# A change to a kernel

A Trainium2 kernel in raw Bass. Each change is traced through the code before it is run; then its result is given, and at the end why.

## The inputs

From the reference program:

~~~python
kernel_name = 'mk_seq_postln_d1_jaxref_r8_310f0e'
~~~

The reference program's inputs, by name, type and shape:

~~~text
L0_attn_x: float32 [16, 512, 128]
L0_attn_Wq: float32 [128, 128]
L0_attn_Wk: float32 [128, 128]
L0_attn_Wv: float32 [128, 128]
L0_attn_Wo: float32 [128, 128]
L0_attn_G1: float32 [128, 8]
L0_attn_G2: float32 [8, 128]
L0_attn_gamma: float32 [128]
L0_attn_beta: float32 [128]
L0_attn_theta: float32 [16, 1, 8]
L0_ffn_router_w: float32 [8, 128]
L0_ffn_rg: float32 [8, 128, 512]
L0_ffn_ru: float32 [8, 128, 512]
L0_ffn_rd: float32 [8, 512, 128]
L0_ffn_sg: float32 [128, 1024]
L0_ffn_su: float32 [128, 1024]
L0_ffn_sd: float32 [1024, 128]
~~~

## The kernel

This version passes the check below. Parts that the changes do not touch are left out, as marked.

~~~python
import concourse.bass as bass
from concourse import mybir
from contextlib import ExitStack
f32 = mybir.dt.float32
f32r = mybir.dt.float32r
bf16 = mybir.dt.bfloat16
i32 = mybir.dt.int32
u32 = mybir.dt.uint32
ALU = mybir.AluOpType
ACT = mybir.ActivationFunctionType
AX = mybir.AxisListType
P = 128
# ... lines 13 to 18 stand in the diff
SLOTS = E * CAP
CT = CAP // P
GROUPS = [(0, 4), (4, 4), (8, 2)]
EPS = 1e-5
EPS_RMS = 2.0 ** -23
FAR = 16384.0
# ... lines 25 to 31 stand in the diff
    ctx = ExitStack()
    with ctx:
        def sb(name, shape, dt=f32):
            return ctx.enter_context(nc.sbuf_tensor(name, shape, dt))
        def sem(name):
            return ctx.enter_context(nc.semaphore(name))
        xg_d = nc.dram_tensor("dispatched_rows", [SLOTS, D], f32, kind="Internal").ap()
        yd_d = nc.dram_tensor("expert_rows", [SLOTS + P, D], f32, kind="Internal").ap()
        x1_d = nc.dram_tensor("x1_rows", [B, P, NC * D], f32, kind="Internal").ap()
# ... lines 41 to 47 stand in the diff
        headmask = sb("headmask", [P, 2, 64])
        bits = sb("bits", [P, 3, 8])
        pairmask = sb("pairmask", [P, 3])
        iota8 = sb("iota8", [P, 2 * NC, 8])
        eoff = sb("eoff", [P, NC, 8])
# ... lines 53 to 60 left out
        rwt_s = sb("rwt_s", [P, E])
# ... lines 62 to 70 left out
        xb = sb("xb", [P, 2, NC, D])
        xhi = sb("xhi", [P, 2, S], f32r)
        xlo = sb("xlo", [P, 2, S], f32r)
        sq = sb("sq", [P, 2, S])
# ... lines 75 to 84 stand in the diff
        wv = sb("wv", [P, NC, D])
        s1 = sb("s1", [P, NC, D])
        x1 = sb("x1", [P, 2, NC, D])
        x1T = sb("x1T", [P, S])
# ... lines 89 to 94 left out
        rr = sb("rr", [P, 2, 2, NC])
        lg = sb("lg", [P, NC, 8])
        m8 = sb("m8", [P, NC, 8])
        ix8 = sb("ix8", [P, NC, 8], u32)
        ixf = sb("ixf", [P, 2, NC])
        oh = sb("oh", [P, 2 * NC, 8])
        mb = sb("mb", [P, NC, 8], bf16)
# ... lines 102 to 104 left out
        slotv = sb("slotv", [P, NC, 8])
        pick = sb("pick", [P, 2 * NC, 8])
        slotf = sb("slotf", [P, 2 * NC])
        gap = sb("gap", [P, NC])
        gapr = sb("gapr", [P, NC])
        tw = sb("tw", [P, NC])
# ... lines 111 to 114 left out
        we_hi = sb("we_hi", [P, 2, 2, FR], f32r)
        we_lo = sb("we_lo", [P, 2, 2, FR], f32r)
        ws_hi = sb("ws_hi", [P, 2, FS], f32r)
        ws_lo = sb("ws_lo", [P, 2, FS], f32r)
        sd_s = sb("sd_s", [P, FS // P, D])
        flat = lambda t: t[:].rearrange({4: "p a b c -> p (a b c)", 3: "p a b -> p (a b)", 5: "p a b c d -> p (a b c d)"}[len(t.shape)])
        xg = flat(QM)[:, 0:2 * CT * D].rearrange("p (e j d) -> p e j d", e=2, j=CT)
        ye = flat(VP)[:, 0:2 * CT * D].rearrange("p (e j d) -> p e j d", e=2, j=CT)
# ... lines 123 to 135 stand in the diff
        pe_qk = sem("qk_projected")
        pe_vg = sem("vg_projected")
        pe_kt = sem("k_by_token")
        pe_E = sem("energies")
        pe_S = sem("state_summed")
        pe_av = sem("attention_out")
# ... lines 142 to 154 stand in the diff
        sp_x1 = sem("x1_stored"); sp_rt = sem("route_stored"); x1_free = sem("x1_kept"); rt_free = sem("route_kept"); sp_woke = sem("sync_woke")
        e_ld = sem("expert_weights_loaded"); e_ldx = sem("expert_rows_loaded"); e_xT = sem("e_transposed"); e_gu = sem("e_gate_up"); e_dn = sem("e_down")
        e_hi = sem("e_xhi"); e_lo = sem("e_xlo"); e_silu = sem("e_silu"); e_h = sem("e_hidden"); e_y = sem("e_copied")
        e_w = sem("e_weights_split"); e_yst = sem("e_stored"); ye_free = sem("e_rows_kept"); s_ld = sem("shared_loaded"); s_w = sem("shared_split")
        m_ld = sem("m_loaded"); m_xT = sem("m_transposed"); m_hi = sem("m_xhi"); m_lo = sem("m_xlo"); m_gu = sem("m_gate_up")
        m_silu = sem("m_silu"); m_h = sem("m_hidden"); m_dn = sem("m_down"); m_g = sem("m_gathered"); m_z = sem("m_sums")
        m_bn = sem("m_stats"); m_ag = sem("m_moments"); m_ve = sem("m_variance_eps"); m_r = sem("m_rstd"); m_o = sem("m_normed")
        m_st = sem("m_stored"); m_woke_v = sem("m_vector_woke"); m_woke_g = sem("m_gpsimd_woke")
        def need(eng, s, value):
            if not isinstance(value, int) or value > 0:
                eng.wait_ge(s, value)
        def hold(eng, s, value, woke):
            if not isinstance(value, int) or value > 0:
                eng.wait_ge(s, value)
                eng.sem_inc(woke, 1)
        def last(n):
            return min(n, B - 1) if isinstance(n, int) else n
        def within(b, lo, hi):
            return not isinstance(b, int) or lo <= b <= hi
# ... lines 174 to 197 left out
        def _(sp):
# ... lines 199 to 264 left out
            def step(m, par):
# ... lines 266 to 271 left out
                if within(m, 1, B):
                    hold(sp, m_o, 4 * m, sp_woke)
                    hold(sp, m_st, 16 * (m - 1), sp_woke)
                    sp.dma_start(out_v[m - 1], x1[:, 1 - par]).then_inc(m_st, 16)
            stage3(sp, step)
            sp.wait_ge(m_st, 16 * B)
        @block.gpsimd
        def _(gp):
            g = nc.gpsimd
            g.memset(zeros[:], 0.0).then_inc(c_pool, 1)
            g.memset(ident[:], 0.0).then_inc(c_pool, 1)
            g.memset(causal[:], 1.0).then_inc(c_pool, 1)
            g.memset(before_f[:], 1.0).then_inc(c_pool, 1)
            g.memset(ones[:], 1.0).then_inc(c_pool, 1)
            g.memset(headmask[:], 1.0).then_inc(c_pool, 1)
            g.memset(bits[:], 1.0).then_inc(c_pool, 1)
            g.memset(minus_half[:], -0.5).then_inc(c_pool, 1)
            g.memset(seen[:], 0.0).then_inc(c_pool, 1)
            g.iota(iota8[:], [[0, 2 * NC], [1, 8]], base=0, channel_multiplier=0,
                   allow_small_or_imprecise_dtypes=True).then_inc(c_pool, 1)
            g.iota(eoff[:], [[0, NC], [CAP, 8]], base=0, channel_multiplier=0,
                   allow_small_or_imprecise_dtypes=True).then_inc(c_pool, 1)
            g.iota(pos_n[:], [[1, S]], base=0, channel_multiplier=0,
                   allow_small_or_imprecise_dtypes=True).then_inc(c_pool, 1)
# ... lines 296 to 303 stand in the diff
            g.affine_select(out=hm, in_=hm, compare_op=ALU.is_ge, fill=0.0, base=0,
                            pattern=[[0, 2], [-16, 8], [0, 8]], channel_multiplier=1).then_inc(c_pool, 1)
            for v in (0, 1):
                g.affine_select(out=bits[:, v, 0:4], in_=bits[:, v, 0:4], compare_op=ALU.is_ge, fill=0.0, base=-16 * v,
# ... lines 308 to 314 stand in the diff
                g.affine_select(out=bits[:, v, 0:4], in_=bits[:, v, 0:4], compare_op=ALU.is_ge, fill=0.0, base=15 + 16 * v,
                                pattern=[[32, 4]], channel_multiplier=-1).then_inc(c_pool, 1)
            g.affine_select(out=bits[:, 2], in_=bits[:, 2], compare_op=ALU.is_ge, fill=0.0, base=7,
                            pattern=[[16, 8]], channel_multiplier=-1).then_inc(c_pool, 1)
            g.memset(VP[:, 0], 0.0).then_inc(c_pool, 1)
            g.memset(VP[:, 1], 0.0).then_inc(c_pool, 1)
            xg_r = xg_d.rearrange("(e p j) d -> e p (j d)", e=E, p=P)
# ... lines 322 to 328 stand in the diff
                if within(b, 1, B):
                    need(gp, v_ve, 2 * b - 1)
# ... lines 331 to 337 stand in the diff
                if within(b, -1, 14):
                    by_pair(0)
                    by_pair(1)
                if within(b, 1, B):
                    need(gp, v_ve, 2 * b)
                    g.tensor_tensor(rr[:, 1 - par], vq[:], minus_half[:].rearrange("p (a c) -> p a c", a=2),
                                    ALU.pow).then_inc(g_r2, 1)
                if within(b, -1, 14):
                    need(gp, ld_x, 16 * (f + 1))
                    need(gp, v_ln, 8 * (f - 1))
                    g.tensor_tensor(xb[:, 1 - par], xin[:, 1 - par], bet[:].unsqueeze(1).broadcast_to([P, NC, D]),
                                    ALU.add).then_inc(g_xb, 1)
# ... lines 350 to 357 left out
            def split_shared(i):
                gp.wait_ge(s_ld, 64)
                g.tensor_copy(ws_hi[:, i], sraw[i]).then_inc(s_w, 1)
                gp.wait_ge(s_w, 2 * i + 1)
                g.tensor_tensor(ws_lo[:, i], sraw[i], ws_hi[:, i].bitcast(f32), ALU.subtract).then_inc(s_w, 1)
            def step(e, par):
                for i in (0, 1):
# ... lines 365 to 367 left out
                    g.tensor_tensor(we_lo[:, par, i], wraw[:, par, i], we_hi[:, par, i].bitcast(f32),
                                    ALU.subtract).then_inc(e_w, 1)
# ... lines 370 to 372 left out
            gp.wait_ge(e_yst, 16 * E)
            def step(m, par):
# ... lines 375 to 382 left out
                if within(m, 1, B):
                    need(gp, m_ve, m)
                    g.tensor_tensor(rs[:], ve[:], minus_half[:, 0:NC], ALU.pow).then_inc(m_r, 1)
            stage3(gp, step)
        @block.scalar
        def _(act):
            a = nc.scalar
            act.wait_ge(c_pool, 1)
# ... lines 391 to 401 stand in the diff
                a.activation(oT[:, par, P * c:P * (c + 1)], OB[:, P * c:P * (c + 1)], ACT.Copy).then_inc(a_out, 1)
            def values(f, par, i):
                need(act, pe_vg, 2 * f + i + 1)
                need(act, pe_av, 4 * (f - 1))
                for c in (0, 1):
                    src = PB[i][:, 256 * c:256 * c + D].rearrange("p (j i d) -> p j i d", j=4, i=4)
                    a.activation(vp_view(par, 2 * i + c), src, ACT.Copy).then_inc(a_v, 1)
                need(act, v_y, f - 1)
                src = PB[i][:].rearrange("p (c n) -> p c n", c=2)[:, :, D:2 * D]
                dst = th[:, par].rearrange("p (c n) -> p c n", c=NC)[:, 2 * i:2 * i + 2]
                a.activation(dst, src, ACT.Tanh, scale=0.5).then_inc(a_th, 1)
            def step(b, par):
                f, fp = b + 1, 1 - par
                front = within(b, -1, 14)
                if within(b, 1, B):
                    copy_out(b - 1, 3, 1 - par)
                if front:
# ... lines 419 to 430 stand in the diff
                if within(b, 0, B - 1):
                    copy_out(b, 1, par)
                if front:
                    silu(f, fp, 3)
                    values(f, fp, 0)
                    values(f, fp, 1)
# ... lines 437 to 451 stand in the diff
            stage1(act, step)
            def step(e, par):
                def split(k, kp):
                    for i, (t0, n) in enumerate(GROUPS):
# ... lines 456 to 458 left out
                        a.activation(xgT_hi[:, kp, P * t0:P * (t0 + n)], PB[(3 * kp + i) % 2][:, 0:P * n],
                                     ACT.Copy).then_inc(e_hi, 1)
                def group(n):
                    for f in range(4):
# ... lines 463 to 466 left out
                        a.activation(sq[:, f % 2, 0:w], EB[f % 2][:, 0:w], ACT.Silu).then_inc(e_silu, 1)
                def rows(n):
# ... lines 469 to 472 left out
                    a.activation(ye[:, par, t0:t0 + cnt], (OB, SBK)[(n + par) % 2][:, 0:P * cnt].rearrange("p (t d) -> p t d", t=cnt),
                                 ACT.Copy).then_inc(e_y, 1)
# ... lines 475 to 485 left out
            def step(m, par):
                def split(k, kp):
                    need(act, m_xT, k + 1)
                    need(act, m_gu, 8 * (k - 1))
                    a.activation(xhi[:, kp], PB[kp][:], ACT.Copy).then_inc(m_hi, 1)
                if isinstance(m, int) and m == 0:
                    split(0, 0)
                if within(m, 0, B - 1):
                    for f in range(8):
                        need(act, m_gu, 8 * m + f + 1)
                        need(act, m_h, 8 * m + f - 1)
                        a.activation(sq[:, f % 2], EB[f % 2][:], ACT.Silu).then_inc(m_silu, 1)
                        if f == 5 and within(m, 0, B - 2):
                            split(m + 1, 1 - par)
            stage3(act, step)
        @block.vector
# ... lines 502 to 513 stand in the diff
            link(v.tensor_scalar(phase[:, 0:1], pairmask[:, 2:3], 0.25, None, ALU.mult))
            link(v.tensor_scalar(phase[:, 1:2], pairmask[:, 2:3], 1.5707963267948966, None, ALU.mult))
            dve.wait_ge(ld_w, 9 * 16)
            link(v.tensor_scalar(table[:, 0], pos_n[:], theta_s[:, 0:1], None, ALU.mult))
            link(v.tensor_scalar(table[:, 1], pos_n[:], theta_s[:, 1:2], None, ALU.mult))
            link(v.tensor_scalar(turns, table[:], 0.15915494309189535, phase[:, 0:1], ALU.mult, ALU.add))
            link(v.tensor_scalar(turns, turns, MAGIC, None, ALU.add))
            link(v.tensor_scalar(turns, turns, MAGIC, None, ALU.subtract))
# ... lines 522 to 529 left out
            link(v.tensor_copy(wvg_hi[:], sq[:, 1, 0:2 * D]))
            link(v.tensor_tensor(wvg_lo[:], sq[:, 1, 0:2 * D], wvg_hi[:].bitcast(f32), ALU.subtract))
            def turn(f, fp, i):
                dst = (QT, KT)[i // 2][:, fp, i % 2]
                need(dve, a_silu, 4 * f + i + 1)
                if i == 0 and isinstance(f, int) and f == 0:
                    dve.wait_ge(c_sin, 1)
                need(dve, pe_av, 4 * (f - 1))
                if i < 2:
# ... lines 539 to 555 stand in the diff
                hold(dve, s_bn, 4 * n + 4, woke)
                for c in range(NC):
                    v.bn_aggr(dst[:, c], st[:, c]).then_inc(s_ag, 1)
                need(dve, s_ag, 4 * n + 4)
            def step(b, par):
                f, fp = b + 1, 1 - par
                front, core = within(b, -1, 14), within(b, 0, B - 1)
                back, route = within(b, 1, B), within(b, 2, B + 1)
                R = 9 * (b - 2)
                if core:
                    mask(b, par, 0)
                if front:
# ... lines 568 to 589 stand in the diff
                    turn(f, fp, 0)
                if back:
                    need(dve, pe_wo, b)
                    need(dve, a_th, 2 * b)
                    v.scalar_tensor_tensor(y2[:].rearrange("p c d -> p (c d)"), th[:, 1 - par], 1.0, PB[0][:], ALU.add,
                                           ALU.mult).then_inc(v_y, 1)
                    need(dve, v_y, b)
                    moments(y2, mv, 2 * (b - 1), v_bn, v_ag, v_woke)
# ... lines 598 to 603 stand in the diff
                    turn(f, fp, 3)
                if back:
                    for c in range(NC):
                        v.scalar_tensor_tensor(wv[:, c], y2[:, c], mv[:, c, 0:1], gam[:], ALU.subtract,
                                               ALU.mult).then_inc(v_ln, 1)
# ... lines 609 to 611 left out
                    for c in range(NC):
                        v.scalar_tensor_tensor(s1[:, c], wv[:, c], rs[:, c:c + 1], xb[:, 1 - par, c], ALU.mult,
                                               ALU.add).then_inc(v_ln, 1)
                    need(dve, v_ln, 8 * b)
                    moments(s1, mv2, 2 * (b - 1) + 1, v_bn, v_ag, v_woke)
                    v.tensor_scalar(vq[:, 0], mv2[:, :, 1], EPS, None, ALU.add).then_inc(v_M2, 1)
# ... lines 618 to 620 left out
                    v.tensor_tensor(vq[:, 1], vq[:, 1], mv2[:, :, 1], ALU.mult).then_inc(v_M2, 1)
                    need(dve, v_M2, 3 * (b - 1) + 3)
                    v.tensor_scalar(vq[:, 1], vq[:, 1], EPS_RMS, None, ALU.add).then_inc(v_ve, 1)
                if core:
# ... lines 625 to 644 stand in the diff
                    v.tensor_scalar(wts[:, par, 0:NC], tw[:], 0.5, 0.5, ALU.mult, ALU.add).then_inc(v_P, 1)
                    v.tensor_scalar(wts[:, par, NC:2 * NC], tw[:], -0.5, 0.5, ALU.mult, ALU.add).then_inc(v_wts, 1)
                if back:
                    need(dve, g_r2, b)
                    need(dve, x1_free, b)
                    need(dve, g_sc, P * (b - 1))
# ... lines 651 to 658 stand in the diff
                    for i, (t0, n) in enumerate(GROUPS):
                        need(dve, e_hi, 3 * k + i + 1)
                        if i == 0:
                            need(dve, e_gu, 12 * (k - 1))
                        cols = slice(P * t0, P * (t0 + n))
                        v.tensor_tensor(xgT_lo[:, kp, cols], PB[(3 * kp + i) % 2][:, 0:P * n],
                                        xgT_hi[:, kp, cols].bitcast(f32), ALU.subtract).then_inc(e_lo, 1)
                def group(n):
                    hp = (n + par) % 2
                    for f in range(4):
# ... lines 669 to 673 left out
                        v.tensor_tensor(he[:, hp, f, 0:w], sq[:, f % 2, 0:w], EB[2 + f % 2][:, 0:w],
                                        ALU.mult).then_inc(e_h, 1)
# ... lines 676 to 683 left out
            def step(m, par):
                def split(k, kp):
                    need(dve, m_hi, k + 1)
                    need(dve, m_gu, 8 * (k - 1))
                    v.tensor_tensor(xlo[:, kp], PB[kp][:], xhi[:, kp].bitcast(f32), ALU.subtract).then_inc(m_lo, 1)
# ... lines 689 to 714 left out
                if comb:
                    need(dve, m_z, 9 * (m - 1) + 8)
                    need(dve, m_dn, m)
                    v.tensor_tensor(y2[:].rearrange("p c d -> p (c d)"), s1[:].rearrange("p c d -> p (c d)"),
                                    (OB, SBK)[q][:], ALU.add).then_inc(m_z, 1)
                    need(dve, m_z, 9 * m)
                    moments(y2, mv, m - 1, m_bn, m_ag, m_woke_v)
                    v.tensor_scalar(ve[:], mv[:, :, 1], EPS, None, ALU.add).then_inc(m_ve, 1)
# ... lines 723 to 728 left out
                if comb:
                    need(dve, m_r, m)
                    need(dve, m_st, 16 * (m - 2))
                    for c in range(NC):
                        v.tensor_scalar(x1[:, q, c], y2[:, c], mv[:, c, 0:1], rs[:, c:c + 1], ALU.subtract,
                                        ALU.mult).then_inc(m_o, 1)
# ... lines 735 to 738 left out
        def _(pe):
            t = nc.tensor
            pe.wait_ge(ld_w, 9 * 16)
            t.matmul(PB[0][:, 0:D], g1t_s[:], g2_s[:], start=True, stop=True).then_inc(c_g, 1)
            pe.wait_ge(c_pool, 13)
            def three(dst, w_hi, w_lo, x_hi, x_lo):
                t.matmul(dst, w_hi, x_hi, start=True, stop=False)
# ... lines 746 to 763 stand in the diff
                f, fp = b + 1, 1 - par
                front, core = within(b, -1, 14), within(b, 0, B - 1)
# ... lines 766 to 846 stand in the diff
                        for c in (0, 1):
                            tok = slice(P * (2 * i + c), P * (2 * i + c + 1))
# ... lines 849 to 870 stand in the diff
                    for k in (1, 2, 3):
# ... lines 872 to 895 stand in the diff
                def turn_rows(k, kp):
                    need(pe, e_ldx, 16 * (k + 1))
                    for i, (t0, n) in enumerate(GROUPS):
                        bank = (3 * kp + i) % 2
                        need(pe, e_lo, 3 * k + i - 1)
                        for c in range(n):
                            ins = t.transpose(PB[bank][:, P * c:P * (c + 1)], xg[:, kp, t0 + c], ident[:])
                        ins.then_inc(e_xT, 1)
                def gate_up(n):
# ... lines 905 to 909 left out
                    for f in range(4):
                        need(pe, e_h, 12 * e + 4 * n + f - 1)
                        ff = slice(P * f, P * (f + 1))
                        for gu in (0, 1):
                            ins = three(EB[2 * gu + f % 2][:, 0:w], we_hi[:, par, gu, ff], we_lo[:, par, gu, ff],
                                        xgT_hi[:, par, cols], xgT_lo[:, par, cols])
                        ins.then_inc(e_gu, 1)
                def down(n):
# ... lines 918 to 920 left out
                    for c in range(GROUPS[n][1]):
                        for f in range(4):
                            ins = t.matmul((OB, SBK)[hp][:, P * c:P * (c + 1)], he[:, hp, f, P * c:P * (c + 1)],
# ... lines 924 to 937 left out
            def step(m, par):
                def turn_rows(k, kp):
                    need(pe, m_ld, 48 * (k + 1))
                    need(pe, m_lo, k - 1)
                    for c in range(NC):
                        ins = t.transpose(PB[kp][:, P * c:P * (c + 1)], xin[:, kp, c], ident[:])
                    ins.then_inc(m_xT, 1)
                def down(k, kp):
                    need(pe, m_h, 8 * (k + 1))
                    need(pe, m_z, 9 * (k - 1))
                    for c in range(NC):
                        for f in range(8):
                            ins = t.matmul((OB, SBK)[kp][:, P * c:P * (c + 1)], hs[kp][:, f, P * c:P * (c + 1)],
# ... lines 951 to 954 left out
                if within(m, 0, B - 1):
                    need(pe, m_lo, m + 1)
                    need(pe, m_hi, m + 1)
                    for f in range(8):
                        need(pe, m_h, 8 * m + f - 1)
                        ff = slice(P * f, P * (f + 1))
                        for gu in (0, 1):
                            ins = three(EB[2 * gu + f % 2][:], ws_hi[:, gu, ff], ws_lo[:, gu, ff], xhi[:, par], xlo[:, par])
# ... lines 963 to 993 left out
~~~

## The check

Each version is built for the chip and then run in the instruction-level simulator with its race detector on. The run must end, and the outputs must be finite and agree with the reference within bounds. A version can fail by a data race, a semaphore race, a deadlock, NaN or inf, wrong values, a read of memory that it has not written, or a refusal by the build. The simulator fills memory that was never written with NaN and refuses most reads of bytes that still belong to an earlier tile. The race detector takes semaphore waits and drains, with what follows from them, as order. Queue order serves between TensorE's matmuls and transposes, except in the row-tile case below; on another engine it does not order a compute instruction's write after an earlier compute instruction's read, whatever the distance. It also counts as data races, when nothing orders them, two engines on one PSUM bank and 32-partition quadrant, reads included; two matmuls from different row tiles of one tiling mode into one bank and quadrant; and two Pool instructions in which different Q7 cores both read or both write the same 16 partitions, the cores being counted from each operand's start partition. A wait on an engine's compute instruction covers its earlier compute instructions. Most reads of SBUF or PSUM bytes last written under another tensor's name are refused, padding included.

## Change 1, to the kernel above

~~~diff
--- before.py
+++ after.py
@@ -13,6 +13,8 @@
 D = 128
 B, S = 16, 512
 NC = S // P
+T = 64
+NS = S // T - 1
 H, HD = 16, 8
 E, FR, FS = 8, 512, 1024
 CAP = int(1.25 * B * S / E)
@@ -25,7 +27,6 @@
 TWO_PI = [6.28125, 0.0019350051879882812, 3.01991598e-07]
 MAGIC = 12582912.0
 PI_IN = 3.1415925
-GP = {"KA": 0}
 def build(nc, x, wqk, wvg, g1t, g2, wo, gamma, beta, theta, rwt, rg, ru, rd, sg, su, sd, out):
     x_v = x.rearrange("b (c p) d -> b p c d", p=P)
     out_v = out.rearrange("b (c p) d -> b p c d", p=P)
@@ -41,7 +42,7 @@
         slot_d = nc.dram_tensor("slots", [B, P, 2 * NC], i32, kind="Internal").ap()
         weight_d = nc.dram_tensor("weights", [B, P, 2 * NC], f32, kind="Internal").ap()
         ident = sb("ident", [P, P])
-        causal = sb("causal", [P, P])
+        causal = sb("causal", [P, T])
         before = sb("before", [P, P], bf16)
         before_f = sb("before_f", [P, P])
         ones = sb("ones", [P, P], bf16)
@@ -75,10 +76,10 @@
         QT = sb("QT", [P, 2, 2, S])
         KT = sb("KT", [P, 2, 2, S])
         QM = sb("QM", [P, 2, 2, 2, S])
-        Kt = sb("Kt", [P, 2, 3, 256])
+        Kt = sb("Kt", [P, 2, NC, 256])
         VP = sb("VP", [P, 2, NC, 512])
-        EM = sb("EM", [P, 2, 4, 512])
-        SM = sb("SM", [P, 2, 128])
+        EM = sb("EM", [P, 2, 4, 256])
+        SM = sb("SM", [P, 8, 128])
         oT = sb("oT", [P, 2, S])
         th = sb("th", [P, 2, S])
         y2 = sb("y2", [P, NC, D])
@@ -123,13 +124,14 @@
         wraw = flat(QT).rearrange("p (e g n) -> p e g n", e=2, g=2)
         wd = flat(KT)[:, 0:2 * FR].rearrange("p (e f d) -> p e f d", e=2, f=FR // P)
         sraw = [flat(Kt)[:, 0:FS], flat(KT)[:, 2 * FR:2 * FR + FS]]
-        he = EM
+        he = sb("he", [P, 2, FR // P, S])
         hs = [flat(QM).rearrange("p (f n) -> p f n", n=S), flat(VP).rearrange("p (f n) -> p f n", n=S)]
         ge = flat(QT).rearrange("p (m k c d) -> p m k c d", m=2, k=2, c=NC)
         slot3 = sb("slot3", [P, 2, 2 * NC], i32)
         wts3 = sb("wts3", [P, 2, 2 * NC])
-        banks = [ctx.enter_context(nc.psum_tensor(f"bank{i}", [P, 512], f32)) for i in range(8)]
-        EB, PB, OB, SBK = banks[0:4], banks[4:6], banks[6], banks[7]
+        EB4 = ctx.enter_context(nc.psum_tensor("energy_banks", [P, 4, 512], f32))
+        banks = [ctx.enter_context(nc.psum_tensor(f"bank{i}", [P, 512], f32)) for i in range(4)]
+        EB, PB, OB, SBK = [EB4[:, q] for q in range(4)], banks[0:2], banks[2], banks[3]
         ld_w = sem("weights_loaded"); ld_x = sem("x_loaded"); c_pool = sem("pool_constants")
         c_dve = sem("dve_constants"); c_sin = sem("table_ready"); c_g = sem("g1g2_product"); c_warm = sem("act_table_warm")
         pe_xT = sem("x_transposed")
@@ -142,13 +144,13 @@
         pe_wo = sem("wo_projected")
         pe_x1T = sem("x1_transposed")
         pe_lg = sem("logits")
-        pe_pos = sem("positions")
+        pe_woke = sem("tensor_woke"); pe_pos = sem("positions")
         a_xhi = sem("xhi_ready"); a_silu = sem("silu_ready"); a_v = sem("v_ready"); a_th = sem("gate_ready")
         a_kt = sem("kt_ready"); a_out = sem("out_copied"); a_x1T = sem("x1T_ready"); a_tw = sem("route_tanh")
         v_xlo = sem("xlo_ready"); v_qk = sem("qk_turned"); v_mask = sem("energies_masked"); v_S = sem("state_masked")
         v_y = sem("gated"); v_bn = sem("stats"); v_ag = sem("moments"); v_ve = sem("variance_eps"); v_ln = sem("ln_steps")
         v_x1 = sem("x1_ready"); v_lg = sem("logits_copied"); v_rt = sem("route_steps"); v_M = sem("choices_ready")
-        v_gap = sem("gap_ready"); v_slot = sem("slots_ready"); v_wts = sem("weights_ready"); v_woke = sem("vector_woke")
+        v_gap = sem("gap_ready"); v_slot = sem("slots_ready"); v_pos = sem("positions_read"); v_wts = sem("weights_ready"); v_woke = sem("vector_woke")
         v_M2 = sem("mean_square_steps"); v_P = sem("slot_steps")
         g_qm = sem("q_by_pair"); g_xb = sem("x_beta"); g_r1 = sem("rstd1"); g_r2 = sem("rstd2"); g_woke = sem("gpsimd_woke")
         g_sc = sem("rows_dispatched")
@@ -296,8 +298,11 @@
             gp.wait_ge(c_pool, 12)
             g.affine_select(out=ident[:], in_=ident[:], compare_op=ALU.not_equal, fill=1.0, base=0,
                             pattern=[[-1, P]], channel_multiplier=1).then_inc(c_pool, 1)
-            g.affine_select(out=causal[:], in_=causal[:], compare_op=ALU.is_ge, fill=0.0, base=0,
-                            pattern=[[1, P]], channel_multiplier=-1).then_inc(c_pool, 1)
+            for n, rows in ((13, slice(0, T)), (14, slice(T, P))):
+                gp.wait_ge(c_pool, n)
+                g.affine_select(out=causal[rows], in_=causal[rows], compare_op=ALU.is_ge, fill=0.0, base=0,
+                                pattern=[[1, T]], channel_multiplier=-1).then_inc(c_pool, 1)
+            gp.wait_ge(c_pool, 15)
             g.affine_select(out=before_f[:], in_=before_f[:], compare_op=ALU.is_gt, fill=0.0, base=0,
                             pattern=[[1, P]], channel_multiplier=-1).then_inc(c_pool, 1)
             hm = headmask[:].rearrange("p t (h j) -> p t h j", h=8)
@@ -308,7 +313,7 @@
                                 pattern=[[-32, 4]], channel_multiplier=1).then_inc(c_pool, 1)
             g.affine_select(out=bits[:, 2], in_=bits[:, 2], compare_op=ALU.is_ge, fill=0.0, base=0,
                             pattern=[[-16, 8]], channel_multiplier=1).then_inc(c_pool, 1)
-            gp.wait_ge(c_pool, 19)
+            gp.wait_ge(c_pool, 20)
             g.affine_select(out=hm, in_=hm, compare_op=ALU.is_ge, fill=0.0, base=15,
                             pattern=[[0, 2], [16, 8], [0, 8]], channel_multiplier=-1).then_inc(c_pool, 1)
             for v in (0, 1):
@@ -322,7 +327,7 @@
             for e in range(E):
                 gp.dma_start(xg_r[e], zeros[:]).then_inc(g_sc, 16)
             gp.wait_ge(c_dve, 2)
-            gp.wait_ge(c_pool, 25)
+            gp.wait_ge(c_pool, 26)
             gp.wait_ge(ld_w, 9 * 16)
             def step(b, par):
                 f = b + 1
@@ -331,7 +336,7 @@
                     g.tensor_tensor(rs[:], ve[:], minus_half[:, 0:NC], ALU.pow).then_inc(g_r1, 1)
                 def by_pair(t):
                     hold(gp, v_qk, 4 * f + t + 1, g_woke)
-                    hold(gp, pe_E, 16 * (f - 1), g_woke)
+                    hold(gp, pe_E, 8 * (f - 1), g_woke)
                     for v in (0, 1):
                         g.tensor_scalar(QM[:, 1 - par, t, v], QT[:, 1 - par, t], pairmask[:, v:v + 1], None,
                                         ALU.mult).then_inc(g_qm, 1)
@@ -391,11 +396,11 @@
             a.activation(warm[:], zeros[:, 0:1], ACT.Silu).then_inc(c_warm, 1)
             act.wait_ge(c_dve, 15)
             a.activation(table[:], table[:], ACT.Sin).then_inc(c_sin, 1)
-            act.wait_ge(c_pool, 25)
+            act.wait_ge(c_pool, 26)
             def silu(f, par, i):
                 need(act, pe_qk, 4 * f + i + 1)
                 need(act, v_qk, 4 * f + i - 1)
-                a.activation(sq[:, i % 2], PB[(1, 1, 0, 1)[i]][:], ACT.Silu).then_inc(a_silu, 1)
+                a.activation(sq[:, i % 2], PB[i % 2][:], ACT.Silu).then_inc(a_silu, 1)
             def copy_out(b, c, par):
                 need(act, pe_av, 4 * b + c + 1)
                 need(act, pe_wo, b - 1)
@@ -419,12 +424,13 @@
                     need(act, pe_xT, f + 1)
                     need(act, pe_vg, 2 * f)
                     a.activation(xhi[:, 0], PB[0][:], ACT.Copy).then_inc(a_xhi, 1)
+                if within(b, 2, B + 1):
+                    need(act, pe_x1T, b - 1)
+                    a.activation(x1T[:], PB[1][:], ACT.Copy).then_inc(a_x1T, 1)
+                if front:
                     silu(f, fp, 0)
                 if within(b, 0, B - 1):
                     copy_out(b, 0, par)
-                if within(b, 2, B + 1):
-                    need(act, v_gap, b - 1)
-                    a.activation(tw[:], gapr[:], ACT.Tanh, scale=0.5).then_inc(a_tw, 1)
                 if front:
                     silu(f, fp, 1)
                     silu(f, fp, 2)
@@ -437,15 +443,14 @@
                 if within(b, 0, B - 1):
                     copy_out(b, 2, par)
                 if front:
-                    for i, n in ((0, 2), (1, 1)):
+                    for i in (0, 1):
                         need(act, pe_kt, 2 * f + i + 1)
-                        need(act, pe_S, 3 * (f - 1))
-                        a.activation(Kt[:, fp, 2 * i:2 * i + n], PB[i][:, 0:256 * n].rearrange("p (c n) -> p c n", c=n),
+                        need(act, pe_S, NS * (f - 1))
+                        a.activation(Kt[:, fp, 2 * i:2 * i + 2], PB[i][:].rearrange("p (c n) -> p c n", c=2),
                                      ACT.Copy).then_inc(a_kt, 1)
-                if within(b, 1, B):
-                    need(act, pe_x1T, b)
-                    need(act, pe_lg, b - 1)
-                    a.activation(x1T[:], PB[0][:], ACT.Copy).then_inc(a_x1T, 1)
+                if within(b, 2, B + 1):
+                    need(act, v_gap, b - 1)
+                    a.activation(tw[:], gapr[:], ACT.Tanh, scale=0.5).then_inc(a_tw, 1)
             def vp_view(par, c):
                 v = VP[:, par, c]
                 return bass.AP(tensor=v.tensor, offset=v.offset, ap=[list(v.ap[0]), [128, 4], [40, 4], [1, 8]])
@@ -502,12 +507,13 @@
         def _(dve):
             v = nc.vector
             n_c = [0]
+            dve.sem_inc(v_pos, 2)
             turns = QM[:, 0, 0]
             def link(ins):
                 n_c[0] += 1
                 ins.then_inc(c_dve, 1)
                 dve.wait_ge(c_dve, n_c[0])
-            dve.wait_ge(c_pool, 23)
+            dve.wait_ge(c_pool, 24)
             link(v.tensor_reduce(pairmask[:, 0:2], bits[:, 0:2, 0:4], AX.X, ALU.add))
             link(v.tensor_reduce(pairmask[:, 2:3], bits[:, 2:3], AX.X, ALU.add))
             link(v.tensor_copy(before[:], before_f[:]))
@@ -539,17 +545,18 @@
                     need(dve, g_qm, 4 * (f - 2) + 2 * (i + 1))
                 v.tensor_tensor(dst, sq[:, i % 2], table[:, i % 2], ALU.mult).then_inc(v_qk, 1)
             def mask(b, par, c):
-                for q in range(4):
-                    need(dve, pe_E, 16 * b + 4 * c + q + 1)
+                for i in (0, 1):
+                    need(dve, pe_E, 8 * b + 2 * c + i + 1)
                     need(dve, pe_av, 4 * b + c - 1)
-                    v.tensor_tensor(EM[:, c % 2, q].rearrange("p (h n) -> p h n", h=4),
-                                    EB[q][:].rearrange("p (h n) -> p h n", h=4),
-                                    causal[:].unsqueeze(1).broadcast_to([P, 4, P]), ALU.mult).then_inc(v_mask, 1)
-                if c < 3:
-                    need(dve, pe_S, 3 * b + c + 1)
-                    need(dve, pe_av, 4 * b + c)
-                    v.tensor_tensor(SM[:, c % 2], SBK[:, 0:128], headmask[:].rearrange("p t n -> p (t n)"),
-                                    ALU.mult).then_inc(v_S, 1)
+                    v.tensor_tensor(EM[:, c % 2, 2 * i:2 * i + 2].rearrange("p q (h n) -> p q h n", h=4),
+                                    EB4[:, 2 * i:2 * i + 2, 0:4 * T].rearrange("p q (h n) -> p q h n", h=4),
+                                    causal[:].unsqueeze(1).unsqueeze(1).broadcast_to([P, 2, 4, T]), ALU.mult).then_inc(v_mask, 1)
+                    k = 2 * c + i
+                    if k < NS:
+                        need(dve, pe_S, NS * b + k + 1)
+                        need(dve, pe_av, 4 * (b - 1) + (k + 1) // 2 + 1)
+                        v.tensor_tensor(SM[:, k], SBK[:, 0:128], headmask[:].rearrange("p t n -> p (t n)"),
+                                        ALU.mult).then_inc(v_S, 1)
             def moments(src, dst, n, s_bn, s_ag, woke):
                 for c in range(NC):
                     v.bn_stats(st[:, c], src[:, c]).then_inc(s_bn, 1)
@@ -568,22 +575,6 @@
                     need(dve, a_xhi, f + 1)
                     need(dve, pe_vg, 2 * f)
                     v.tensor_tensor(xlo[:, 0], PB[0][:], xhi[:, 0].bitcast(f32), ALU.subtract).then_inc(v_xlo, 1)
-                if route:
-                    hold(dve, v_lg, b - 1, v_woke)
-                    for c in range(NC):
-                        v.max(m8[:, c], lg[:, c]).then_inc(v_rt, 1)
-                    hold(dve, v_rt, R + 4, v_woke)
-                    for c in range(NC):
-                        v.max_index(ix8[:, c], m8[:, c], lg[:, c]).then_inc(v_rt, 1)
-                    v.tensor_tensor(gap[:], m8[:, :, 0], m8[:, :, 1], ALU.subtract).then_inc(v_rt, 1)
-                    need(dve, v_rt, R + 9)
-                    v.tensor_tensor(gapr[:], gap[:], rr[:, par, 1], ALU.mult).then_inc(v_gap, 1)
-                    v.tensor_copy(ixf[:].rearrange("p k c -> p c k"), ix8[:, :, 0:2]).then_inc(v_M, 1)
-                    need(dve, v_M, 6 * (b - 2) + 1)
-                    v.tensor_tensor(oh[:], iota8[:], ixf[:].rearrange("p k c -> p (k c)").unsqueeze(2).broadcast_to([P, 2 * NC, 8]),
-                                    ALU.is_equal).then_inc(v_M, 1)
-                    need(dve, v_M, 6 * (b - 2) + 2)
-                    v.tensor_tensor(mb[:], oh[:, 0:NC], oh[:, NC:2 * NC], ALU.add).then_inc(v_M, 1)
                 if core:
                     mask(b, par, 1)
                 if front:
@@ -598,6 +589,24 @@
                     v.tensor_scalar(ve[:], mv[:, :, 1], 4 * EPS, None, ALU.add).then_inc(v_ve, 1)
                 if core:
                     mask(b, par, 2)
+                if route:
+                    need(dve, pe_lg, b - 1)
+                    v.tensor_copy(lg[:].rearrange("p c e -> p (c e)"), PB[1][:, 0:8 * NC]).then_inc(v_lg, 1)
+                    hold(dve, v_lg, b - 1, v_woke)
+                    for c in range(NC):
+                        v.max(m8[:, c], lg[:, c]).then_inc(v_rt, 1)
+                    hold(dve, v_rt, R + 4, v_woke)
+                    for c in range(NC):
+                        v.max_index(ix8[:, c], m8[:, c], lg[:, c]).then_inc(v_rt, 1)
+                    v.tensor_tensor(gap[:], m8[:, :, 0], m8[:, :, 1], ALU.subtract).then_inc(v_rt, 1)
+                    need(dve, v_rt, R + 9)
+                    v.tensor_tensor(gapr[:], gap[:], rr[:, par, 1], ALU.mult).then_inc(v_gap, 1)
+                    v.tensor_copy(ixf[:].rearrange("p k c -> p c k"), ix8[:, :, 0:2]).then_inc(v_M, 1)
+                    need(dve, v_M, 6 * (b - 2) + 1)
+                    v.tensor_tensor(oh[:], iota8[:], ixf[:].rearrange("p k c -> p (k c)").unsqueeze(2).broadcast_to([P, 2 * NC, 8]),
+                                    ALU.is_equal).then_inc(v_M, 1)
+                    need(dve, v_M, 6 * (b - 2) + 2)
+                    v.tensor_tensor(mb[:], oh[:, 0:NC], oh[:, NC:2 * NC], ALU.add).then_inc(v_M, 1)
                 if front:
                     turn(f, fp, 1)
                     turn(f, fp, 2)
@@ -625,20 +634,21 @@
                     mask(b, par, 3)
                 if route:
                     need(dve, pe_pos, b - 1)
-                    posb = PB[1][:, 64:64 + 8 * NC].rearrange("p (c e) -> p c e", c=NC)
+                    posb = SBK[:, P:P + 8 * NC].rearrange("p (c e) -> p c e", c=NC)
                     v.tensor_scalar(over[:], posb, float(CAP), FAR, ALU.is_ge, ALU.mult).then_inc(v_P, 1)
-                    v.tensor_tensor(slotv[:], posb, eoff[:], ALU.add).then_inc(v_P, 1)
+                    v.tensor_tensor(slotv[:], posb, eoff[:], ALU.add).then_inc(v_pos, 1)
                     v.tensor_reduce(seen_f[:], mb[:].rearrange("p c e -> p e c"), AX.X, ALU.add).then_inc(v_P, 1)
-                    need(dve, v_P, 6 * (b - 2) + 3)
+                    need(dve, v_P, 5 * (b - 2) + 2)
+                    need(dve, v_pos, b + 1)
                     v.tensor_tensor(slotv[:], slotv[:], over[:], ALU.add).then_inc(v_P, 1)
                     v.tensor_tensor(seen[:], seen[:], seen_f[:], ALU.add).then_inc(v_M, 1)
-                    need(dve, v_P, 6 * (b - 2) + 4)
+                    need(dve, v_P, 5 * (b - 2) + 3)
                     for k in (0, 1):
                         v.tensor_tensor(pick[:, NC * k:NC * (k + 1)], oh[:, NC * k:NC * (k + 1)], slotv[:],
                                         ALU.mult).then_inc(v_M, 1)
                     need(dve, v_M, 6 * (b - 2) + 6)
                     v.tensor_reduce(slotf[:], pick[:], AX.X, ALU.add).then_inc(v_P, 1)
-                    need(dve, v_P, 6 * (b - 2) + 5)
+                    need(dve, v_P, 5 * (b - 2) + 4)
                     need(dve, rt_free, b - 1)
                     v.tensor_scalar(slot[:, par], slotf[:], float(SLOTS), None, ALU.min).then_inc(v_slot, 1)
                     need(dve, a_tw, b - 1)
@@ -651,8 +661,6 @@
                     for c in range(NC):
                         v.tensor_scalar(x1[:, 1 - par, c], s1[:, c], mv2[:, c, 0:1], rr[:, 1 - par, 0, c:c + 1],
                                         ALU.subtract, ALU.mult).then_inc(v_x1, 1)
-                    need(dve, pe_lg, b)
-                    v.tensor_copy(lg[:].rearrange("p c e -> p (c e)"), PB[1][:, 0:8 * NC]).then_inc(v_lg, 1)
             stage1(dve, step)
             def step(e, par):
                 def split(k, kp):
@@ -746,18 +754,18 @@
                 t.matmul(dst, w_hi, x_lo, start=False, stop=False)
                 return t.matmul(dst, w_lo, x_hi, start=False, stop=True)
             def project(f, i):
-                bank = (1, 1, 0, 1)[i]
+                bank = i % 2
                 if i == 0:
                     need(pe, a_xhi, f + 1)
                     need(pe, v_xlo, f + 1)
-                    need(pe, v_lg, f - 2)
-                    need(pe, a_kt, 2 * f)
                 elif i == 1:
+                    need(pe, a_x1T, f - 2)
+                elif i == 2:
                     need(pe, a_silu, 4 * f + 1)
-                elif i == 2:
                     need(pe, v_y, f - 1)
                 else:
                     need(pe, a_silu, 4 * f + 2)
+                    need(pe, v_lg, f - 2)
                 cols = slice(P * i, P * (i + 1))
                 three(PB[bank][:], wqk_hi[:, cols], wqk_lo[:, cols], xhi[:, 0], xlo[:, 0]).then_inc(pe_qk, 1)
             def step(b, par):
@@ -766,81 +774,101 @@
                 back, route = within(b, 1, B), within(b, 2, B + 1)
                 if isinstance(b, int) and b == -1:
                     pe.wait_ge(c_dve, 20)
-                def energies(c):
-                    tok = slice(P * c, P * (c + 1))
-                    if c == 0:
+                def energies(c, i):
+                    if c == 0 and i == 0:
                         need(pe, v_qk, 4 * b + 4)
                         need(pe, g_qm, 4 * b + 4)
-                    for q in range(4):
-                        need(pe, v_mask, 16 * b + 4 * c + q - 3)
+                    need(pe, v_mask, 8 * b + 2 * c + i - 1)
+                    for q in (2 * i, 2 * i + 1):
                         rows = slice(32 * q, 32 * q + 32)
                         for half in (0, 1):
-                            ins = t.matmul(EB[q][:, 256 * half:256 * half + 256], KT[rows, par, half, tok],
-                                           QM[rows, par, half, :, tok], start=True, stop=True)
-                        ins.then_inc(pe_E, 1)
-                def state(c):
-                    if c == 0:
+                            for s in (0, 1):
+                                tok = slice(P * c + T * s, P * c + T * (s + 1))
+                                ins = t.matmul(EB4[T * s:T * (s + 1), q, 2 * T * half:2 * T * (half + 1)],
+                                               KT[rows, par, half, tok], QM[rows, par, half, :, tok], start=True, stop=True)
+                    ins.then_inc(pe_E, 1)
+                    k = 2 * c + i
+                    if k == NS:
+                        return
+                    if k == 0:
                         need(pe, a_kt, 2 * b + 2)
                         need(pe, a_v, 4 * b + 4)
-                        need(pe, v_S, 3 * b)
-                    else:
-                        need(pe, v_S, 3 * b + c)
+                        need(pe, v_pos, b)
+                    need(pe, v_S, NS * b + k)
+                    tok = slice(T * i, T * (i + 1))
                     for half in (0, 1):
-                        ins = t.matmul(SBK[:, 64 * half:64 * half + 64], Kt[:, par, c, P * half:P * half + P],
-                                       v_rows(par, c, half), start=(c == 0 and half == 0), stop=True,
+                        ins = t.matmul(SBK[:, T * half:T * half + T], Kt[tok, par, c, P * half:P * half + P],
+                                       v_rows(par, c, half, tok), start=(k == 0 and half == 0), stop=True,
                                        skip_group_check=True)
                     ins.then_inc(pe_S, 1)
                 def attend(b, par, c):
-                    tok = slice(P * c, P * (c + 1))
                     need(pe, a_out, 4 * b + c)
-                    need(pe, a_v, 4 * b + 4)
-                    if c > 0:
-                        need(pe, v_S, 3 * b + c)
+                    need(pe, v_S, NS * b + 2 * c)
+                    hold(pe, v_mask, 8 * b + 2 * c + 2, pe_woke)
+                    for s in (0, 1):
+                        tok = slice(P * c + T * s, P * c + T * (s + 1))
+                        keys = slice(T * s, T * (s + 1))
+                        k = 2 * c + s
                         for half in (0, 1):
-                            t.matmul(OB[64 * half:64 * half + 64, tok], SM[:, (c - 1) % 2, 64 * half:64 * half + 64],
-                                     QT[:, par, half, tok], start=True, stop=False)
-                    need(pe, v_mask, 16 * b + 4 * c + 4)
-                    for i in range(4):
-                        for j in range(4):
-                            h = 4 * j + i
-                            half, q, pair = h // 8, (h % 8) // 2, h % 2
-                            e0 = 256 * half + P * pair
-                            ins = t.matmul(OB[32 * j:32 * j + 32, tok], VP[:, par, c, 32 * h:32 * h + 32],
-                                           EM[:, c % 2, q, e0:e0 + P], start=(c == 0 and i == 0), stop=(i == 3))
+                            if k > 0:
+                                t.matmul(OB[T * half:T * half + T, tok], SM[:, k - 1, T * half:T * half + T],
+                                         QT[:, par, half, tok], start=True, stop=False)
+                        for i in range(4):
+                            for j in range(4):
+                                h = 4 * j + i
+                                half, q, pair = h // 8, (h % 8) // 2, h % 2
+                                e0 = 2 * T * half + T * pair
+                                ins = t.matmul(OB[32 * j:32 * j + 32, tok], VP[keys, par, c, 32 * h:32 * h + 32],
+                                               EM[keys, c % 2, q, e0:e0 + T], start=(k == 0 and i == 0), stop=(i == 3))
                     ins.then_inc(pe_av, 1)
+                def chunk(c):
+                    energies(c, 0)
+                    energies(c, 1)
                 if core:
-                    energies(0)
-                    state(0)
+                    chunk(0)
                 if within(b, 1, B):
                     attend(b - 1, 1 - par, 3)
                 if front:
                     need(pe, ld_x, 16 * (f + 1))
-                    need(pe, a_x1T, f - 2)
                     need(pe, a_kt, 2 * f)
                     for c in range(NC):
                         ins = t.transpose(PB[0][:, P * c:P * (c + 1)], xin[:, fp, c], ident[:])
                     ins.then_inc(pe_xT, 1)
+                if route:
+                    need(pe, v_x1, 4 * (b - 1))
+                    need(pe, a_kt, 2 * last(b) + 2)
+                    if isinstance(b, int):
+                        need(pe, v_lg, b - 2)
+                    for c in range(NC):
+                        ins = t.transpose(PB[1][:, P * c:P * (c + 1)], x1[:, par, c], ident[:])
+                    ins.then_inc(pe_x1T, 1)
+                if front:
                     project(f, 0)
                 if core:
-                    energies(1)
-                    state(1)
+                    chunk(1)
                     attend(b, par, 0)
+                if front:
+                    project(f, 1)
                 if back:
                     need(pe, a_out, 4 * b)
-                    need(pe, a_xhi, last(b + 1) + 1)
-                    need(pe, v_xlo, last(b + 1) + 1)
+                    need(pe, a_silu, 4 * last(b + 1) + 1)
+                    if isinstance(b, int):
+                        need(pe, v_y, b - 1)
                     for c in range(NC):
                         ins = t.matmul(PB[0][:, P * c:P * (c + 1)], oT[:, 1 - par, P * c:P * (c + 1)], wo_s[:],
                                        start=True, stop=True)
                     ins.then_inc(pe_wo, 1)
-                if front:
-                    project(f, 1)
+                if route:
+                    need(pe, a_x1T, b - 1)
+                    need(pe, a_silu, 4 * last(b + 1) + 2)
+                    for c in range(NC):
+                        ins = t.matmul(PB[1][:, 8 * c:8 * c + 8], x1T[:, P * c:P * (c + 1)], rwt_s[:], start=True, stop=True)
+                    ins.then_inc(pe_lg, 1)
+                if core:
+                    chunk(2)
+                    attend(b, par, 1)
+                if front:
                     project(f, 2)
-                if core:
-                    energies(2)
-                    state(2)
-                    attend(b, par, 1)
-                if front:
                     project(f, 3)
                     for i in (0, 1):
                         need(pe, a_silu, 4 * f + 3 + i)
@@ -849,22 +877,22 @@
                             ins = three_r(PB[i][:, 256 * c:256 * c + 256], tok)
                         ins.then_inc(pe_vg, 1)
                 if core:
-                    energies(3)
+                    chunk(3)
                     attend(b, par, 2)
                 if front:
                     need(pe, v_qk, 4 * f + 4)
-                    for i, n in ((0, 2), (1, 1)):
+                    for i in (0, 1):
                         need(pe, a_v, 4 * f + 2 * i + 2)
                         need(pe, a_th, 2 * f + i + 1)
-                        for c in range(n):
+                        for c in (0, 1):
                             for half in (0, 1):
                                 ins = t.transpose(PB[i][:, 256 * c + P * half:256 * c + P * half + P],
                                                   KT[:, fp, half, P * (2 * i + c):P * (2 * i + c + 1)], ident[:])
                         ins.then_inc(pe_kt, 1)
                 if route:
                     need(pe, v_M, 6 * (b - 2) + 3)
-                    need(pe, a_kt, 2 * last(b + 1) + 2)
-                    o = PB[1][:, 64:64 + 8 * NC]
+                    need(pe, v_S, NS * (last(b) + 1))
+                    o = SBK[:, P:P + 8 * NC]
                     t.matmul(o.rearrange("p (c e) -> p c e", c=NC), ones[:], seen[:].unsqueeze(1).broadcast_to([P, NC, 8]),
                              start=True, stop=False)
                     mf = mb[:].rearrange("p c e -> p (c e)")
@@ -872,24 +900,12 @@
                         t.matmul(o[:, 8 * k:8 * NC], ones[:], mf[:, 0:8 * (NC - k)], start=False, stop=False,
                                  skip_group_check=True)
                     t.matmul(o, before[:], mf, start=False, stop=True).then_inc(pe_pos, 1)
-                if back:
-                    need(pe, v_x1, 4 * b)
-                    need(pe, a_kt, 2 * last(b + 1) + 1)
-                    for c in range(NC):
-                        ins = t.transpose(PB[0][:, P * c:P * (c + 1)], x1[:, 1 - par, c], ident[:])
-                    ins.then_inc(pe_x1T, 1)
-                    need(pe, a_x1T, b)
-                    need(pe, a_kt, 2 * last(b + 1) + 2)
-                    need(pe, v_P, 6 * (b - 2) + 2)
-                    for c in range(NC):
-                        ins = t.matmul(PB[1][:, 8 * c:8 * c + 8], x1T[:, P * c:P * (c + 1)], rwt_s[:], start=True, stop=True)
-                    ins.then_inc(pe_lg, 1)
             def three_r(dst, tok):
                 t.matmul(dst, xhi[:, 0, tok], wvg_hi[:], start=True, stop=False)
                 t.matmul(dst, xhi[:, 0, tok], wvg_lo[:], start=False, stop=False)
                 return t.matmul(dst, xlo[:, 0, tok], wvg_hi[:], start=False, stop=True)
-            def v_rows(par, c, half):
-                v = VP[:, par, c]
+            def v_rows(par, c, half, tok):
+                v = VP[tok, par, c]
                 return bass.AP(tensor=v.tensor, offset=v.offset + 256 * half, ap=[list(v.ap[0]), [128, 2], [40, 4], [1, 8]])
             stage1(pe, step)
             def step(e, par):
~~~

### Trace

1. The diff, in order.
- Constants: `T = 64`, `NS = 7`.
- `causal` becomes [P,64]. Kt gets 4 chunks, EM 256 columns per q, SM 8 slots, and `he` its own tensor.
- PSUM: `EB4` takes four banks as one tensor, plus four single banks.
- New semaphores `pe_woke` and `v_pos`.
- Pool: causal is built by two selects, and c_pool counts move 19→20, 23→24, 25→26. `by_pair` waits pe_E 8(f-1).
- ACT: silu uses bank `i % 2`; x1T moves early, tw late; Kt copies become 2+2.
- DVE: mask works in two halves with seven states; the route block moves after mask 2; positions move to SBK[:,128:160]; v_P drops to 5 per step.
- PE: energies, state and attend work in 64-token halves; the x1T transposes move to PB[1], and they and the logits come one step later.

2. Pool constants. Twelve instructions, ident is 13, the causal halves are 14 and 15, and before_f follows `gp.wait_ge(c_pool, 15)`. One extra instruction shifts each later threshold by one; PE's wait for 13 still means ident. The second half starts at partition 64, so its cores 0–3 write what cores 4–7 set in the memset; the waits for 12 to 14 separate them. Both calls use base 0, which is right if the channel counts from the operand's start. The Trainium skill does not say; two calls with equal bases make sense only so.

3. Energies. `EB4[T*s:..., q, ...]` gets KT[rows 32q]. Does a bank meet two row tiles? Bank q is fed only by row tile q. Reuse: call n=8b+2c+i waits v_mask n-1, the mask of call n-2, which held the same two banks. For b=0, c=1, i=0, n=2: v_mask≥1. Column layout is 128·half+64·pair+token, which matches `e0`. The mask operands have three free dimensions, 2×4×64. KT and QM start on the same partitions.

4. State. k=0 uses Kt rows 0–63 and k=1 rows 64–127, all into SBK: two row tiles, one bank. `need(pe, v_S, NS*b+k)` puts the DVE read of state k-1, itself behind pe_S, between them. The sum over k=0..6 clears once at k=0, half 0; half 1 finds clear bits and overwrites, as the Trainium skill's PSUM page describes. k=7 returns early. Kt chunk 3 is written by the second 2-chunk copy, and a_kt 2b+2 covers it.

5. SBK with positions. Positions wait v_S 7(last(b)+1), so all states of the step have been read. The next step's state 0 waits `v_pos` b. The semaphore starts at 2 and gains one per route step, so step b-1 leaves b; at b=3 that is 3, after step 2's `slotv`. `over` reads earlier on the same DVE queue and is covered. All v_pos increments are DVE's, in order. At b=17 the v_M wait lies behind step 16's reads.

6. v_P counts per step: over 1, seen_f 2, slotv 3, slotf 4, first wts 5. The waits +2, +3, +4 agree. v_M remains six: ixf, oh, mb, seen, two picks.

7. Attend, sub-block s=1 reads SM[:,2c], yet `need(pe, v_S, NS*b+2*c)` covers only SM[:,2c-1]. Is SM[:,2c] ordered? On DVE, mask i=0, SM[2c], mask i=1 come in that order; the hold for v_mask 8b+2c+2 waits for mask i=1 and so covers SM[2c]. For c=3, SM[6] precedes v_mask 8b+8. The dropped a_v wait is implied by state 0's a_v 4b+4 earlier on PE.

8. Attend row tiles. VP[0:64] then VP[64:128] write OB, in the same quadrants, with no semaphore between. For s=1, k≥1 always, so two SM matmuls with K=128 stand between, covering all four quadrants. They belong to another tiling mode and overlap both row tiles, so queue order links the s=0 group to SM and SM to the s=1 group. Between chunks `a_out` waits for the copy. Start flags: SM's start clears bits only, after earlier columns are complete; at k=0 each quadrant starts at i=0. The order holds through the SM pair, though it is the thinnest link so far.

9. SM and EM reuse. SM[k] was last read in chunk (k+1)//2 of batch b-1; the wait pe_av 4(b-1)+(k+1)//2+1 is exact. k=5 and 6 need 4b, attained by attend(b-1,3) after chunk 0, while they are masked in masks 2 and 3. EM waits pe_av 4b+c-1, the end of chunk c-2.

10. PB[0]: xT (a_kt 2f), project 0 (a_xhi, v_xlo), wo (a_silu 4f+1), project 2 (v_y b), vg, kt. For symbolic b, wo's missing v_y b-1 wait was made by the previous project 2.
PB[1]: x1T (a_kt 2b+2; the previous lg by project 3's v_lg), project 1 (a_x1T b-1), logits (a_silu 4f+2), project 3 (v_lg b-1), vg, kt. At b=15..17 the integer waits on v_lg and v_y take over.

11. x1T's removed pe_lg wait: ACT waits pe_x1T b-1, and those transposes follow the previous logits on PE. x1[:,par] is overwritten at step b+1, after DVE waited pe_lg at step b. `lg` is rewritten after the previous v_rt R+9 wait.

12. Deadlock. PE's project 3 needs lg, after DVE mask 2, which needs chunk 2, earlier on PE. Turn 0 precedes y; silu 2 needs turn 0 and project 2, and project 2 needs y, which needs wo. wo needs silu 0 only. Logits need silu 1, behind copy_out 0 and attend 0, both earlier. tw follows the Kt copies; DVE needs it only after mask 3. No cycle appears.

13. Space: Kt +2, SM +3, EM −8, he +16, causal −0.25 KiB, net +12.75 KiB. The old total stands in left-out lines and cannot be formed exactly. PSUM is 4+4 banks, exactly full. `he` is written over 0:w by DVE before PE reads it.

14. Weighing: every traced count and reuse closes. The riskiest access is VP[64:128] into OB after VP[0:64], closed by the full-height `SM[:, k - 1, ...]` matmuls between them. Remaining doubts are that link and the unseen space total. The forecast is a pass.

Verdict before the run: it passes the check (chance of passing: 75 in 100).

### Result

The version failed with a data race.

~~~text
PsumBankConflict: PSUM bank conflict (core 0): PE WRITE(bank2) and the earlier PE WRITE(bank2) both use PSUM bank 6, partitions 0-31, and nothing orders them: the earlier instruction is PE instruction #97 and engine PE is only synchronized with PE instructions through #74. PSUM collision: two Tensor Engine matmuls from different row tiles (stationary operands at SBUF partitions 0 and 64, tiling mode 64x32) write the same PSUM bank quadrant (partitions 0-31 and 0-31) without ordering. The PE array runs different row tiles of one tiling mode concurrently; on trn2 this is NRT error 1004 (PSUM_COLLISION) at 4 or more fp32 columns per matmul and silently wrong sums at 1-2 columns.
Prior Instruction I-3963 :  PE Matmult out=[dt.float32@bank2_set:[[512, 32], [1, 64]]] in=[dt.float32@EM_set+320:[[2048, 64], [1, 64]], dt.float32@VP_set+96:[[4096, 64], [1, 32]]] start_tensor_calc=False stop_tensor_calc=True tile_size=(64, 32) tile_position=(0, 0) 
Current Instruction I-3969 :  PE Matmult out=[dt.float32@bank2_set+64:[[512, 32], [1, 64]]] in=[dt.float32@EM_set+131072:[[2048, 64], [1, 64]], dt.float32@VP_set+262144:[[4096, 64], [1, 32]]] start_tensor_calc=False stop_tensor_calc=False tile_size=(64, 32) tile_position=(64, 0) 
~~~

## Trying a fix

Step 8 of the trace names this pair and trusts the `SM` matmuls between. The earlier write is I-3963, `VP_set+96`, s=0, h=3, tile (0, 0); the current one is I-3969, `VP_set+262144`, s=1, h=0, tile (64, 0). PE is synchronized only through #74, before #97, so with both row tiles in this bank and quadrant a completion wait or an explicit drain must stand there.

~~~diff
--- before.py
+++ after.py
@@ -145,5 +145,5 @@
         pe_x1T = sem("x1_transposed")
         pe_lg = sem("logits")
-        pe_woke = sem("tensor_woke"); pe_pos = sem("positions")
+        pe_woke = sem("tensor_woke"); pe_pos = sem("positions"); pe_half = sem("first_half_summed")
         a_xhi = sem("xhi_ready"); a_silu = sem("silu_ready"); a_v = sem("v_ready"); a_th = sem("gate_ready")
         a_kt = sem("kt_ready"); a_out = sem("out_copied"); a_x1T = sem("x1T_ready"); a_tw = sem("route_tanh")
@@ -812,6 +812,9 @@
                         for half in (0, 1):
                             if k > 0:
-                                t.matmul(OB[T * half:T * half + T, tok], SM[:, k - 1, T * half:T * half + T],
-                                         QT[:, par, half, tok], start=True, stop=False)
+                                ins = t.matmul(OB[T * half:T * half + T, tok], SM[:, k - 1, T * half:T * half + T],
+                                               QT[:, par, half, tok], start=True, stop=False)
+                        if s == 1:
+                            ins.then_inc(pe_half, 1)
+                            need(pe, pe_half, 4 * b + c + 1)
                         for i in range(4):
                             for j in range(4):
~~~

The second `SM` matmul of s=1 raises `pe_half` once per chunk, so its count after chunk c of batch b is 4b+c+1. The wait covers every earlier PE write before `VP[64:128]` starts; `a_out` still parts the chunks, and `v_S` parts the row tiles of the state. The increment precedes its own wait, so no deadlock arises. One more semaphore is taken. What remains is a fault hidden behind this one, perhaps in left-out lines. Chance of passing: 77 in 100.

The patched version passed the check.

The run confirms that the row-tile race is gone and that nothing hidden behind it fails the check; the patched version was not run on a chip. The patch cures the fault with a real completion wait. Because `pe_half` rises on the second `SM` matmul, PE also waits for the `SM` pair, although only the `VP[0:64]` matmuls had to be covered. The 64-token halves stay.

## Why change 1 failed

The deciding rule is printed in the check: queue order serves between TensorE's matmuls and transposes, "except in the row-tile case below". The Trainium skill's PSUM page likewise leaves that synchronization to software. Before the change each `VP` matmul took all 128 rows, so one row tile fed `OB`. The same page gives error 1004 for overlap at four or more columns; here there are 64. Whether the `SM` matmuls would prevent the overlap on a chip was not run.

The trace in hindsight. Step 8 found the exact pair and then closed it with "queue order links the s=0 group to SM and SM to the s=1 group". That assumed, without a source, that order passes through a full-height matmul of another tiling mode. The check names only waits and drains, with what follows from them, as order, besides a queue order that does not serve in the row-tile case. Steps 3 and 4 had applied the right test to the neighbouring places: each energy bank has one row tile, and `need(pe, v_S, NS*b+k)` separates the two row tiles of the state. The patched version gives `attend` a wait of the same kind through `pe_half`.

Step 14 repeated the false closure and rested the forecast on it. The deciding counts in steps 5, 6 and 9 hold.

To carry over. When a change splits a contraction into row halves that write one PSUM bank and quadrant, look for a semaphore wait or a drain, or order that follows from them, between the two row tiles; this check did not accept full-height matmuls issued between them as order.
